# A change to a kernel

A Trainium2 kernel in raw Bass. Each change is traced through the code before it is run; then its result is given, and at the end why.

## The inputs

From the reference program:

~~~python
kernel_name = 'mk_xattn_seq_d2_seqx_r4_294ca2'
~~~

The reference program's inputs, by name, type and shape:

~~~text
x: float32 [16, 112, 320]
ctx_768: float32 [16, 375, 192]
L0_xattn_Wq: float32 [320, 320]
L0_xattn_Wk: float32 [192, 320]
L0_xattn_Wv: float32 [192, 320]
L0_xattn_Wq_ca: float32 [4, 320]
L0_xattn_Wk_ca: float32 [192, 320]
L0_xattn_Wv_ca: float32 [192, 320]
L0_xattn_Wout: float32 [320, 320]
L0_xattn_b_out: float32 [320]
L1_xattn_Wq: float32 [320, 320]
L1_xattn_Wk: float32 [192, 320]
L1_xattn_Wv: float32 [192, 320]
L1_xattn_Wo: float32 [320, 320]
L1_xattn_bo: float32 [320]
~~~

## The kernel

This version passes the check below. Parts that the changes do not touch are left out, as marked.

~~~python
from contextlib import ExitStack
import concourse.bass as bass
from concourse import mybir
F32 = mybir.dt.float32
F32R = mybir.dt.float32r
ALU = mybir.AluOpType
ACT = mybir.ActivationFunctionType
AX = mybir.AxisListType.X
B, SQ, HID = 16, 112, 320
SK, CAD, NTOK = 375, 192, 4
SKE = SK - NTOK
SKP = SK + 1
H0, D0 = 8, 40
H1, D1 = 20, 16
KC, NKC = 125, 3
P = 128
SCALE0 = float(D0) ** -0.5
SCALE1 = float(D1) ** -0.5
KV_COLS = 1344
W_K0, W_K1, W_V0, W_V1 = 0, 320, 704, 1024
C_KV = 0
C_WQ0 = 2 * KV_COLS
C_WQ1 = C_WQ0 + 3 * HID
C_WO1 = C_WQ1 + 3 * HID
C_WO0 = C_WO1 + 3 * HID
C_ALL = C_WO0 + 3 * HID
SLOTS, LAG, GROUP = 7, 2, 4
G0, G1 = H0 // GROUP, H1 // GROUP
SLOT_L1 = 2
M_ROW0, M_ROW1 = 3 * D0, 3 * D1
ROWS1 = 64 + 3 * D1
DMAS_K0, DMAS_K1 = 9, 12
MT_BUFS = 4
UNITS = [
    ([("V1_0", -1)], [("q1T_0", -1)], [("V1_1", -1)], [("W2", 1), ("PV2", 0)]),
    ([("q1T_1", -1), ("V1_2", -1)], [("q1T_2", -1)], [("q0", 1)], [("N1a", -2), ("K1_0", 0)]),
    ([("K1_1", 0)], [("S3", 0)], [("N1b", -2), ("S2_0", 1)], [("S2_1", 1)]),
    ([("K1_2", 0)], [("K0_0", 1)], [("hn1T", -2)], [("K0_1", 1)]),
    ([("K0_2", 1)], [("N0", 0), ("p3T", 0)], [("out1", -2)], [("q0T_0", 1)]),
    ([("hn0T", 0), ("V0_0", 1)], [("q0T_1", 1)], [("out0", 0)], [("T2_0", 1)]),
    ([("x1T", 0), ("V0_1", 1)], [("T2_1", 1)], [("q1", 0)], [("V0_2", 1)]),
]
PHASES = range(4)
FIRST_UNITS = ["K0_0", "K0_1", "K0_2", "W2", "q0", "q0T_0", "q0T_1", "S2_0", "S2_1"]
FIRST_SLOTS = [
    ([], [], [], [("W2", 1)]),
    ([], [("T2_0", 0), ("T2_1", 0)], [("V0_0", 0), ("V0_1", 0), ("q0", 1)], [("V0_2", 0), ("PV2", 0), ("K1_0", 0)]),
]
ITERATIONS = range(0, B + 2)
def units_of(t, i, phase):
    units = FIRST_SLOTS if t == 0 and i < len(FIRST_SLOTS) else UNITS
    return [(name, t + off) for name, off in units[i][phase]
            if 0 <= t + off < B and not (off == 1 and t < 0)]
ORDER = [(name, 0) for name in FIRST_UNITS] + [
    u for t in ITERATIONS for i in range(SLOTS) for phase in PHASES for u in units_of(t, i, phase)]
AT = {u: n for n, u in enumerate(ORDER)}
SCORED = {}
for t in range(B + 1):
    first = SLOT_L1 if t < B else SLOT_L1 - 1
    for i in range(SLOTS):
        if i < SLOT_L1 and t < B:
            SCORED[t, i] = (0, t, i)
        elif t >= 1 and first <= i < first + G1:
            SCORED[t, i] = (1, t - 1, i - first)
GROUPS = list(SCORED.values())
NUMBER = {g: n for n, g in enumerate(GROUPS)}
def filled(name, b):
    return AT[name, b] + 1
def bank(name, b):
    return AT[name, b] % 2
def drained(name, b):
    return AT[name, b] // 2 + 1
def scored_at(t, i, before=0):
    n = SLOTS * t + i - before
    return SCORED.get((n // SLOTS, n % SLOTS))
def heads_of(g):
    layer, _, k = g
    return range(GROUP * k, GROUP * k + GROUP)
def xattn_kernel(nc, xT, xpad, ctxT, caS, caT, w_all, w_ca, wqT, bd96, consts, bias, out):
    g_rows = nc.dram_tensor("g_rows", [B, 3, 32, HID], F32, kind="Internal").ap()
    with ExitStack() as ctx:
        def sb(name, shape, dt=F32):
            return ctx.enter_context(nc.sbuf_tensor(name, shape, dt))
        def sem(name):
            return ctx.enter_context(nc.semaphore(name))
        WH = sb("WH", [P, C_ALL], F32R)
        WL = sb("WL", [P, C_ALL], F32R)
        arena = sb("arena", [P, 4928])
        stage = sb("stage", [P, 4, NKC, SKP])
        PT = arena[:, 0:2688].rearrange("p (s k n) -> p s k n", s=2, k=NKC)
        prob2 = arena[:, 2688:3584].rearrange("p (h k) -> p h k", h=H0)
        prob2T = arena[:, 3584:4480].rearrange("p (h q) -> p h q", h=H0)
        hs1T = arena[:, 4480:4928].rearrange("p (c q) -> p c q", c=4)
        k1_hi, k1_lo, k0_hi, k0_lo = (stage[:, i] for i in range(4))
        k0_stack = sb("k0_stack", [P, H0, SKP], F32R)
        k1_stack = [sb(f"k1_stack{i}", [P, H1 // 2, SKP], F32R) for i in range(2)]
        v0 = sb("v0", [P, NKC, H0 * 64])
        v1 = [sb(f"v1_{i}", [P, NKC, H1 * 32]) for i in range(2)]
        ctx_raw = sb("ctx_raw", [P, 2, SKP])
        ctx_hi = [sb(f"ctx_hi{i}", [P, 2, SKP], F32R) for i in range(2)]
        ctx_lo = [sb(f"ctx_lo{i}", [P, SKP], F32R) for i in range(2)]
        x_raw = sb("x_raw", [P, 3, SQ])
        x_hi = sb("x_hi", [P, 3, SQ], F32R)
        x_lo = sb("x_lo", [P, 2, SQ], F32R)
        qn = sb("qn", [SQ, H1 * 64], F32R)
        q0T = sb("q0T", [P, H0, SQ], F32R)
        q1T = sb("q1T", [P, H1 // 2, 2, SQ], F32R)
        odd_rows = sb("odd_rows", [P, 1])
        xp = sb("xp", [SQ, H0 * 64])
        act_hi = sb("act_hi", [P, 3, SQ], F32R)
# ... lines 111 to 128 left out
        one = cst[:, 160:161]
# ... lines 130 to 140 left out
        p3w = sb("p3w", [SQ, 3, H0 * NTOK])
        p3T = sb("p3T", [96, SQ], F32R)
        negmax3 = sb("negmax3", [SQ, H0])
        sum3 = sb("sum3", [SQ, H0])
# ... lines 145 to 153 left out
        def weight_part(i, whole):
            if i in (1, 3):
                kv = whole[:, C_KV:C_WQ0].rearrange("p (c n) -> p c n", c=2)
                return kv[:, :, W_K0:W_K0 + HID] if i == 1 else kv[:, :, W_K1:KV_COLS]
            at = {0: C_WQ0, 2: C_WQ1, 4: C_WO0, 5: C_WO1}[i]
            return whole[:, at:at + 3 * HID].unsqueeze(1)
# ... lines 160 to 170 left out
        bankS = ctx.enter_context(nc.psum_tensor("bankS", [P, 2, 512], F32))
        bankST = ctx.enter_context(nc.psum_tensor("bankST", [P, NKC, 512], F32))
        bankO = ctx.enter_context(nc.psum_tensor("bankO", [P, 512], F32))
        bankX = [ctx.enter_context(nc.psum_tensor(f"bankX{i}", [P, 512], F32)) for i in range(2)]
# ... lines 175 to 202 left out
        xp_loaded = sem("xp_loaded")
        k0_stacked = sem("k0_stacked")
        k1_stacked = [sem(f"k1_stacked{i}") for i in range(2)]
        k1_stacked_pool = [sem(f"k1_stacked_pool{i}") for i in range(2)]
# ... lines 207 to 225 left out
        w2_expanded = sem("w2_expanded")
        x_split = sem("x_split")
        ctx_split = sem("ctx_split")
        xb_ready = sem("xb_ready")
        x1b_ready = sem("x1b_ready")
# ... lines 231 to 243 left out
        x_chain = sem("x_chain")
        ctx_chain = sem("ctx_chain")
        splits = {u: n for n, u in enumerate(u for u in ORDER if u[0] in ("hn0T", "x1T", "hn1T"))}
        recips = {u: n for n, u in enumerate(u for u in ORDER if u[0] in ("N0", "N1a", "N1b"))}
        def k1_moves(b, r):
            nch = 3 if r < 4 else 2
            moves = []
            for part, src in enumerate((k1_lo, k1_hi, k1_hi)):
                to = 64 * (r % 2) + D1 * part
                moves.append((k1_stack[b % 2][to:to + D1, r // 2:r // 2 + 4 * (nch - 1) + 1:4, :].bitcast(F32),
                              src[D1 * r:D1 * r + D1, 0:nch, :]))
            return moves
        block = ctx.enter_context(nc.Block())
        @block.sync
        def _(sp):
# ... lines 259 to 262 left out
            def load_weights(i):
                sp.dma_start(raw_weights[i], weight_part(i, w_all)).then_inc(w_loaded[i], 16)
            def load_x(b):
                if b > 0:
                    sp.wait_ge(x_split, b)
                    sp.wait_ge(ca_split, b)
                    sp.wait_ge(unit_filled, filled("W2", b - 1))
                sp.dma_start(x_raw[:, :, :].rearrange("p c q -> p (c q)").unsqueeze(1), xT_cols[:, b:b + 1, :])\
                    .then_inc(x_loaded, 16)
                sp.dma_start(ca_raw[:, :].unsqueeze(1), caS_cols[:, b:b + 1, :]).then_inc(ca_loaded, 16)
            def load_ctx(b):
                if b > 0:
                    sp.wait_ge(ctx_split, b)
                sp.dma_start(ctx_raw[:, :, :].rearrange("p c n -> p (c n)").unsqueeze(1), ctx_cols[:, b:b + 1, :])\
                    .then_inc(ctx_loaded, 16)
            def load_xp(b):
                if b > 0:
                    sp.wait_ge(xb_ready, b)
                    sp.wait_ge(unit_filled, filled("PV2", b - 1))
                sp.dma_start(xp[:, :].unsqueeze(1), xp_cols[:, b:b + 1, :]).then_inc(xp_loaded, 16)
            def stack_k0(b, rs):
                if b == 0:
                    sp.wait_ge(zeroed, 2)
                else:
                    sp.wait_ge(st_done, NUMBER[0, b - 1, 1] + 1)
                sp.wait_ge(bank_drained[bank("K0_2", b)], drained("K0_2", b))
                for r in rs:
                    nch = 3 if r < 2 else 2
                    for part, src in enumerate((k0_lo, k0_hi, k0_hi)):
                        to = D0 * part
                        sp.dma_start(k0_stack[to:to + D0, r:r + 3 * (nch - 1) + 1:3, :].bitcast(F32),
                                     src[D0 * r:D0 * r + D0, 0:nch, :]).then_inc(k0_stacked, 16)
            def stack_k1(b, rs):
                if b < 2:
                    sp.wait_ge(zeroed, 5)
                else:
                    sp.wait_ge(st_done, NUMBER[1, b - 2, G1 - 1] + 1)
                sp.wait_ge(bank_drained[bank("K1_2", b)], drained("K1_2", b))
                for r in rs:
                    for dst, src in k1_moves(b, r):
                        sp.dma_start(dst, src).then_inc(k1_stacked[b % 2], 16)
            sp.dma_start(cst[:, :], consts).then_inc(const_loaded, 16)
            load_weights(1)
            load_ctx(0)
            sp.dma_start(bd[:, :, :], bd96).then_inc(bd_loaded, 16)
            load_x(0)
            load_weights(0)
            load_weights(4)
            load_weights(3)
            load_xp(0)
            load_weights(2)
            load_weights(5)
            sp.dma_start(bias_sb[:, :, :], bias).then_inc(bias_loaded, 16)
            load_ctx(1)
            load_x(1)
            stack_k0(0, range(3))
            for m in range(4):
                sp.wait_ge(g_split, m + 1)
                for j in range(2):
                    rows = slice(4 * (2 * m + j), 4 * (2 * m + j) + 4)
                    for part, src in enumerate((g_lo, g_hi, g_hi)):
                        sp.dma_start(g_rows[:, part, rows, :],
                                     src[64 * j:64 * j + 64, m, :].bitcast(F32)).then_inc(g_stored, 16)
            for t in ITERATIONS:
                if t < B:
                    if t > 0:
                        sp.wait_ge(unit_filled, filled("out0", t - 1))
                    else:
                        sp.wait_ge(g_stored, 16 * 24)
                    sp.dma_start(gst[:, :].bitcast(F32), g_rows[t].rearrange("a r n -> (a r) n"))\
                        .then_inc(g_loaded, 16)
                if t + 2 < B:
                    load_x(t + 2)
                    load_ctx(t + 2)
                if 0 < t < B:
                    stack_k1(t, range(4))
                if t + 1 < B:
                    load_xp(t + 1)
                    stack_k0(t + 1, range(3))
                if t == 0:
                    stack_k1(0, range(4))
                if 0 <= t - 2:
                    sp.wait_ge(bank_drained[bank("out1", t - 2)], drained("out1", t - 2))
                    sp.dma_start(out[t - 2], x1b[t % 2][:, :]).then_inc(out_stored[t % 2], 16)
            for i in range(2):
                sp.wait_ge(out_stored[i], 16 * (B // 2))
        @block.gpsimd
        def _(pool):
            def rounded(hi, src):
                rows, cols = src.shape
                return nc.gpsimd.tensor_tensor(hi, src, one[0:rows, :].broadcast_to((rows, cols)), ALU.mult)
            def split_ca(b):
                pool.wait_ge(ca_loaded, 16 * (b + 1))
                if b > 0:
                    pool.wait_ge(unit_filled, filled("S2_1", b - 1))
                else:
                    pool.wait_ge(ctx_split, 1)
                rounded(ca_st[:, :], ca_raw[:, :]).then_inc(ca_rounded, 1)
                pool.wait_ge(ca_rounded, b + 1)
                nc.gpsimd.tensor_tensor(ca_st[32:64, :], ca_raw[32:64, :], ca_st[32:64, :].bitcast(F32),
                                        ALU.subtract).then_inc(ca_split, 1)
            def split_x(b):
                pool.wait_ge(x_loaded, 16 * (b + 1))
                pool.wait_ge(ca_split, b + 1)
                if b > 0:
                    pool.wait_ge(unit_filled, filled("q0", b - 1))
                rounded(x_hi[:, :, :].rearrange("p c q -> p (c q)"),
                        x_raw[:, :, :].rearrange("p c q -> p (c q)")).then_inc(x_chain, 1)
                pool.wait_ge(x_chain, 2 * b + 1)
                nc.gpsimd.tensor_tensor(x_lo[:, :, :], x_raw[:, 0:2, :], x_hi[:, 0:2, :].bitcast(F32),
                                        ALU.subtract).then_inc(x_chain, 1)
                pool.wait_ge(x_chain, 2 * b + 2)
                nc.gpsimd.tensor_tensor(x_hi[64:128, 2, :], x_raw[64:128, 2, :],
                                        x_hi[64:128, 2, :].bitcast(F32), ALU.subtract).then_inc(x_split, 1)
            def split_ctx(b):
                pool.wait_ge(ctx_loaded, 16 * (b + 1))
                if b > 0:
                    pool.wait_ge(x_split, b + 1)
                    pool.wait_ge(w2_expanded, b + 1)
                if b >= 2:
                    pool.wait_ge(unit_filled, filled("V1_2", b - 2))
                hi, lo = ctx_hi[b % 2], ctx_lo[b % 2]
                rounded(hi[:, :, :].rearrange("p c n -> p (c n)"),
                        ctx_raw[:, :, :].rearrange("p c n -> p (c n)")).then_inc(ctx_chain, 1)
                pool.wait_ge(ctx_chain, 2 * b + 1)
                nc.gpsimd.tensor_tensor(lo[:, :], ctx_raw[:, 0, :], hi[:, 0, :].bitcast(F32),
                                        ALU.subtract).then_inc(ctx_chain, 1)
                pool.wait_ge(ctx_chain, 2 * b + 2)
                nc.gpsimd.tensor_tensor(hi[64:128, 1, :], ctx_raw[64:128, 1, :],
                                        hi[64:128, 1, :].bitcast(F32), ALU.subtract).then_inc(ctx_split, 1)
            def expand_w2(b):
                pool.wait_ge(bank_drained[bank("W2", b)], drained("W2", b))
                pool.wait_ge(x_split, b + 1)
                nc.gpsimd.tensor_tensor(
                    w2bd[:, :, :], w2s[:, :].bitcast(F32).unsqueeze(1).broadcast_to((96, H0, SQ)),
                    mask96.unsqueeze(2).broadcast_to((96, H0, SQ)), ALU.mult).then_inc(w2_expanded, 1)
            def normalise2(b):
                pool.wait_ge(rsum2_done, b + 1)
                pool.wait_ge(w2_expanded if b == 0 else ctx_split, b + 1)
                nc.gpsimd.tensor_tensor(prob2[0:SQ], prob2[0:SQ],
                                        rsum2[:, :].unsqueeze(2).broadcast_to((SQ, H0, SQ)),
                                        ALU.mult).then_inc(prob2_ready, 1)
            def add_bias1(b):
                pool.wait_ge(bank_drained[bank("out0", b)], drained("out0", b))
                if b >= 2:
                    pool.wait_ge(out_stored[b % 2], 16 * (b // 2))
                nc.gpsimd.tensor_tensor(x1b[b % 2][:, :], x1[:, :], bias_sb[:, 1, :], ALU.add)\
                    .then_inc(x1b_ready, 1)
            def add_bias0(b):
                pool.wait_ge(xp_loaded, 16 * (b + 1))
                if b == 0:
                    pool.wait_ge(bias_loaded, 16)
                else:
                    pool.wait_ge(bank_drained[bank("out0", b - 1)], drained("out0", b - 1))
                nc.gpsimd.tensor_tensor(
                    xb[:, :].rearrange("p (h d) -> p h d", h=H0),
                    xp[:, :].rearrange("p (h d) -> p h d", h=H0)[:, :, 0:D0],
                    bias_sb[:, 0, :].rearrange("p (h d) -> p h d", h=H0), ALU.add).then_inc(xb_ready, 1)
            def stack_k1(b, rs):
                if b >= 2:
                    pool.wait_ge(st_done, NUMBER[1, b - 2, G1 - 1] + 1)
                pool.wait_ge(bank_drained[bank("K1_2", b)], drained("K1_2", b))
                for r in rs:
                    for dst, src in k1_moves(b, r):
                        pool.dma_start(dst, src).then_inc(k1_stacked_pool[b % 2], 16)
            nc.gpsimd.memset(qn[:, :].bitcast(F32), 0.0).then_inc(zeroed, 1)
            nc.gpsimd.memset(k0_stack[:, :, :].bitcast(F32), 1.0).then_inc(zeroed, 1)
            nc.gpsimd.memset(odd_rows[:, :], 1.0).then_inc(q1T_zeroed, 1)
            pool.wait_ge(q1T_zeroed, 1)
            nc.gpsimd.memset(odd_rows[0:64, :], 0.0).then_inc(q1T_zeroed, 1)
            pool.wait_ge(const_loaded, 16)
            split_ctx(0)
            split_ca(0)
            split_x(0)
            expand_w2(0)
            pool.wait_ge(w2_expanded, 1)
            pool.wait_ge(gq_done, 4)
            nc.gpsimd.memset(v0[:, :, :], 0.0).then_inc(v_cleared, 1)
            pool.wait_ge(v_cleared, 1)
            nc.gpsimd.memset(v0[:, :, :].rearrange("p k (h d) -> p k h d", d=64)[:, :, :, D0:D0 + 1], 1.0)\
                .then_inc(zeroed, 1)
            split_ca(1)
            split_x(1)
            pool.wait_ge(x_split, 2)
            add_bias0(0)
            normalise2(0)
            for t in ITERATIONS:
                if t + 1 < B:
                    expand_w2(t + 1)
                    split_ctx(t + 1)
                if t == 0:
                    pool.wait_ge(ctx_split, 2)
                    nc.gpsimd.memset(q1T[:, :, :, :].bitcast(F32), 0.0).then_inc(q1T_cleared, 1)
                    nc.gpsimd.memset(k1_stack[1][:, :, :].bitcast(F32), 1.0).then_inc(zeroed, 1)
                    pool.wait_ge(g_stored, 16 * 24)
                    nc.gpsimd.memset(k1_stack[0][:, :, :].bitcast(F32), 1.0).then_inc(zeroed, 1)
                    pool.wait_ge(w_split, 6)
                    for i in range(2):
                        nc.gpsimd.memset(v1[i][:, :, :], 0.0).then_inc(v_cleared, 1)
                        pool.wait_ge(v_cleared, 2 + i)
                        nc.gpsimd.memset(v1[i][:, :, :].rearrange("p k (h d) -> p k h d", d=32)[:, :, :, D1:D1 + 1],
                                         1.0).then_inc(zeroed, 1)
                if t == 0:
                    normalise2(1)
                if t < B:
                    stack_k1(t, range(4, 8))
                if 0 < t < B - 1:
                    normalise2(t + 1)
                if t < B:
                    add_bias1(t)
                if t + 1 < B:
                    add_bias0(t + 1)
                if t + 2 < B:
                    split_ca(t + 2)
                    split_x(t + 2)
        @block.scalar
        def _(act):
            def round_weights(i):
                act.wait_ge(w_loaded[i], 16)
                nc.scalar.activation(weight_part(i, WH), raw_weights[i], ACT.Copy).then_inc(w_rounded, 1)
            def round_g(m):
                act.wait_ge(g_done, m + 1)
                nc.scalar.activation(g_hi[:, m, :], g_banks[m][:, 0:HID], ACT.Copy)\
                    .then_inc(g_rounded, 1)
            def exps(g):
                layer, b, k = g
                n = NUMBER[g]
                dst = PT[:, n % 2]
                act.wait_ge(st_done, n + 1)
                if n >= 2:
                    act.wait_ge(pv_done, n - 1)
                elif n == 1:
                    act.wait_ge(w_split, parts_split[2])
                if layer == 0:
                    nc.scalar.activation(dst[0:KC, 0:2, :], bankST[0:KC, 0:2, 0:GROUP * SQ], ACT.Exp)
                    nc.scalar.activation(dst[0:KC - NTOK, 2, :], bankST[0:KC - NTOK, 2, 0:GROUP * SQ], ACT.Exp)\
                        .then_inc(exp_done, 1)
                else:
                    nc.scalar.activation(dst[0:KC], bankST[0:KC, :, 0:GROUP * SQ], ACT.Exp).then_inc(exp_done, 1)
            def place_m(g):
                layer, b, k = g
                n = NUMBER[g]
                src = mT[:, n % MT_BUFS, :].bitcast(F32)
                act.wait_ge(mT_copied, n + 1)
                if layer == 0:
                    act.dma_start(q0T[M_ROW0:M_ROW0 + 1, GROUP * k:GROUP * k + GROUP, :].bitcast(F32),
                                  src.unsqueeze(1)).then_inc(m0_placed, 16)
                else:
                    act.dma_start(q1T[M_ROW1:M_ROW1 + 1, 2 * k:2 * k + 2, :, :].bitcast(F32),
                                  src.unsqueeze(1)).then_inc(m1_placed, 16)
            def exps2(b, half):
                act.wait_ge(max2_done, 2 * b + half + 1)
                X = bankX[bank(f"S2_{half}", b)]
                for h in range(4 * half, 4 * half + 4):
                    last = nc.scalar.activation(prob2[0:SQ, h, :], X[0:SQ, (h % 4) * SQ:(h % 4 + 1) * SQ], ACT.Exp,
                                                bias=negmax2[:, h:h + 1], accum_out=sum2[:, h:h + 1])
                last.then_inc(bank_drained[bank(f"S2_{half}", b)], 1)
            def unit(name, b):
                X = bankX[bank(name, b)]
                free = bank_drained[bank(name, b)]
                kind, _, i = name.partition("_")
                i = int(i or 0)
                if kind in ("out0", "out1", "N0", "N1a", "N1b"):
                    return
                if kind == "S2":
                    exps2(b, i)
                    return
                if kind == "S3":
                    act.wait_ge(bank_drained[bank("S3", b)], drained("S3", b))
                    nc.scalar.activation(p3[:, :, :], p3[:, :, :], ACT.Exp).then_inc(exp3_done, 1)
                    return
                act.wait_ge(unit_filled, filled(name, b))
                if kind == "K1":
                    if i == 0 and b >= 1:
                        act.wait_ge(k1_stacked[(b - 1) % 2], 16 * DMAS_K1 * ((b - 1) // 2 + 1))
                        act.wait_ge(k1_stacked_pool[(b - 1) % 2], 16 * DMAS_K1 * ((b - 1) // 2 + 1))
                    rows = P if i < 2 else 64
                    nc.scalar.activation(k1_hi[0:rows, i, :].bitcast(F32R), X[0:rows, 0:SKP], ACT.Copy)\
                        .then_inc(k1_rounded, 1)
                elif kind == "K0":
                    if i == 0 and b >= 1:
                        act.wait_ge(k0_stacked, 16 * DMAS_K0 * b)
                    rows = 120 if i < 2 else 80
                    nc.scalar.activation(k0_hi[0:rows, i, :].bitcast(F32R), X[0:rows, 0:SKP], ACT.Copy)\
                        .then_inc(k0_rounded, 1)
                elif kind == "V0":
                    if i == 0 and b == 0:
# ... lines 550 to 563 left out
                elif kind == "q0":
                    if b == 0:
                        act.wait_ge(zeroed, 1)
                    dst = qn[:, 0:H0 * 120].rearrange("p (h a d) -> p h a d", h=H0, a=3)[:, :, 0:3:2, :]
                    src = X[0:SQ, 0:HID].rearrange("p (h d) -> p h d", h=H0).unsqueeze(2)
                    nc.scalar.activation(dst, src.broadcast_to((SQ, H0, 2, D0)), ACT.Copy, scale=SCALE0)\
                        .then_inc(q0_rounded, 1)
                elif kind == "q1":
                    dst = qn[:, :].rearrange("p (h a d) -> p h a d", h=H1, a=4)[:, :, 0:3:2, :]
                    src = X[0:SQ, 0:HID].rearrange("p (h d) -> p h d", h=H1).unsqueeze(2)
                    nc.scalar.activation(dst, src.broadcast_to((SQ, H1, 2, D1)), ACT.Copy, scale=SCALE1)\
                        .then_inc(q1_rounded, 1)
                elif kind == "q0T":
                    if b >= 1:
                        act.wait_ge(st_done, NUMBER[0, b - 1, i] + 1)
                    nc.scalar.activation(q0T[0:M_ROW0, 4 * i:4 * i + 4, :].rearrange("p h q -> p (h q)"),
                                         X[0:M_ROW0, 0:4 * SQ], ACT.Copy).then_inc(free, 1)
                elif kind == "q1T":
                    g = 4 if i < 2 else 2
                    if b == 0:
                        act.wait_ge(q1T_cleared, 1)
                    else:
                        act.wait_ge(st_done, NUMBER[1, b - 1, min(2 * i + 1, G1 - 1)] + 1)
                    nc.scalar.activation(q1T[0:64, 4 * i:4 * i + g, 0, :],
                                         X[0:64, 0:g * SQ].rearrange("p (h q) -> p h q", h=g), ACT.Copy)\
                        .then_inc(q1T_rounded, 1)
                elif kind == "W2":
                    if b >= 1:
                        act.wait_ge(w2_expanded, b)
                    nc.scalar.activation(w2s[:, :], X[0:96, 0:SQ], ACT.Copy, scale=SCALE0).then_inc(w2_rounded, 1)
                elif kind == "T2":
                    nc.scalar.activation(prob2T[0:SQ, 4 * i:4 * i + 4, :].rearrange("p h q -> p (h q)"),
                                         X[0:SQ, 0:4 * SQ], ACT.Copy).then_inc(free, 1)
                elif kind == "PV2":
                    nc.scalar.activation(hs1T.rearrange("p c q -> p (c q)"), X[:, 0:4 * SQ], ACT.Copy)\
                        .then_inc(free, 1)
                elif kind in ("hn0T", "hn1T", "x1T"):
                    nc.scalar.activation(act_hi[:, 0:2, :].rearrange("p c q -> p (c q)"), X[:, 0:2 * SQ], ACT.Copy)
                    nc.scalar.activation(act_hi[0:64, 2, :], X[0:64, 2 * SQ:3 * SQ], ACT.Copy)\
                        .then_inc(t_rounded, 1)
                elif kind == "p3T":
                    nc.scalar.activation(p3T[:, :], X[0:96, 0:SQ], ACT.Copy).then_inc(free, 1)
            def round_p3(b):
                act.wait_ge(p3_ready, b + 1)
                src = p3[:, :, :].rearrange("p h n -> p (h n)").unsqueeze(1)
                nc.scalar.activation(p3w[:, 0:3:2, :].bitcast(F32R), src.broadcast_to((SQ, 2, H0 * NTOK)), ACT.Copy)\
                    .then_inc(p3_rounded, 1)
            act.dma_start(caT_sb[:, :, :], caT).then_inc(w_ca_loaded, 16)
            act.dma_start(wca, w_ca).then_inc(w_ca_loaded, 16)
            act.dma_start(wqT_sb, wqT).then_inc(w_qT_loaded, 16)
            round_weights(1)
            round_weights(0)
            for i in range(3):
                unit(f"K0_{i}", 0)
            unit("W2", 0)
            unit("q0", 0)
            for m in range(4):
                round_g(m)
            unit("q0T_0", 0)
            unit("q0T_1", 0)
            unit("S2_0", 0)
            unit("S2_1", 0)
            round_weights(3)
            round_weights(2)
            for t in ITERATIONS:
                for i in range(SLOTS):
                    late, before = scored_at(t, i, LAG), scored_at(t, i, 1)
                    for u in units_of(t, i, 0):
                        unit(*u)
                    if late:
                        exps(late)
                    for u in units_of(t, i, 1):
                        unit(*u)
                    if before:
                        place_m(before)
                    if i == 3 and t < B:
                        round_p3(t)
                    for phase in (2, 3):
                        for u in units_of(t, i, phase):
                            unit(*u)
                    if (t, i) == (0, 1):
                        round_weights(4)
                        round_weights(5)
        @block.vector
        def _(dve):
            def split_weights(i):
                dve.wait_ge(w_rounded, parts_split[i])
                nc.vector.tensor_tensor(weight_part(i, WL), raw_weights[i], weight_part(i, WH).bitcast(F32),
                                        ALU.subtract).then_inc(w_split, 1)
            def drain_token_products(n):
                for dst in (k2bd, v2bd)[n:n + 1]:
                    dve.wait_ge(token_done, n + 1)
                    for c in range(3):
                        rows = P if c < 2 else 64
                        src = bankST[0:rows, n, c * 64:c * 64 + 64]
                        heads = slice(first_head[c], last_head[c])
                        nh = last_head[c] - first_head[c]
                        last = nc.vector.tensor_tensor(
                            dst[0:rows, c, 0:nh, :], src.unsqueeze(1).broadcast_to((rows, nh, B * NTOK)),
                            mask3[0:rows, c, heads].unsqueeze(2).broadcast_to((rows, nh, B * NTOK)), ALU.mult)
                    last.then_inc(token_drained, 1)
            def drain_query_keys(m):
                dve.wait_ge(gq_done, m + 1)
                nc.vector.tensor_scalar(gq[:, m, :].rearrange("p (b h k) -> p h b k", b=B, h=H0),
                                        gq_banks[m].rearrange("p (h b k) -> p h b k", h=H0, b=B), SCALE0, None,
                                        ALU.mult).then_inc(gq_drained, 1)
            def split_g(m):
                dve.wait_ge(g_rounded, m + 1)
                nc.vector.tensor_tensor(g_lo[:, m, :], g_banks[m][:, 0:HID], g_hi[:, m, :],
                                        ALU.subtract).then_inc(g_split, 1)
            def scaled_lo(dst, src, scale, hi):
                return nc.vector.scalar_tensor_tensor(out=dst, in0=src, scalar=scale, in1=hi, op0=ALU.mult,
                                                      op1=ALU.subtract)
            def maximum(g, pair):
                layer, b, k = g
                n = NUMBER[g]
                keys = SKE if layer == 0 else SK
                dve.wait_ge(scores_done, 2 * n + pair + 1)
                nc.vector.tensor_reduce(negmax[:, n % 2, 2 * pair:2 * pair + 2], bankS[0:SQ, :, 0:keys], axis=AX,
                                        op=ALU.max, negate=True).then_inc(max_done, 1)
            def copy_mT(g):
                n = NUMBER[g]
                dve.wait_ge(mT_done, n + 1)
                nc.vector.tensor_copy(mT[:, n % MT_BUFS, :], bank_mT).then_inc(mT_copied, 1)
            def copy_o(g):
                layer, b, k = g
                n = NUMBER[g]
                dve.wait_ge(pv_done, n + 1)
                if layer == 0:
                    dst, src = o0T[:, 2 * k:2 * k + 2, :].rearrange("p c q -> p (c q)"), bankO[:, 0:2 * SQ]
                else:
                    at = (2 + n % 2) * SQ
                    dst, src = o1T[:, k, :], bankO[:, at:at + SQ]
                nc.vector.tensor_copy(dst, src).then_inc(o_copied, 1)
            def normalised(name, b, dst, X, heads, width, d, rec, ready):
                dve.wait_ge(unit_filled, filled(name, b))
                src = X[0:SQ, 0:heads * width].rearrange("p (h w) -> p h w", h=heads)
                nc.vector.reciprocal(rec.unsqueeze(2), src[:, :, d:d + 1]).then_inc(rec_done, 1)
                dve.wait_ge(rec_done, recips[name, b] + 1)
                nc.vector.tensor_tensor(dst.rearrange("p (h d) -> p h d", h=heads), src[:, :, 0:d],
                                        rec.unsqueeze(2).broadcast_to((SQ, heads, d)), ALU.mult)\
                    .then_inc(bank_drained[bank(name, b)], 1)
            def unit(name, b):
                X = bankX[bank(name, b)]
                free = bank_drained[bank(name, b)]
                kind, _, i = name.partition("_")
# ... lines 710 to 739 left out
                elif kind == "S2":
                    dve.wait_ge(unit_filled, filled(name, b))
                    nc.vector.tensor_reduce(negmax2[:, 4 * i:4 * i + 4],
                                            X[0:SQ, 0:4 * SQ].rearrange("p (h k) -> p h k", h=4), axis=AX,
                                            op=ALU.max, negate=True).then_inc(max2_done, 1)
                elif kind == "S3":
                    dve.wait_ge(unit_filled, filled(name, b))
                    sc = X[0:SQ, 0:H0 * NTOK].rearrange("p (h k) -> p h k", h=H0)
# ... lines 748 to 750 left out
                    nc.vector.tensor_tensor(p3[:, :, :], sc,
                                            negmax3[:, :].unsqueeze(2).broadcast_to((SQ, H0, NTOK)), ALU.add)\
                        .then_inc(free, 1)
                elif kind == "N0":
                    normalised(name, b, hn0[:, :], X, H0, 64, D0, r0[:, :], hn0_ready)
                elif kind == "N1a":
                    normalised(name, b, hn1[:, 0:16 * D1], X, 16, 32, D1, r1[:, 0:16], hn1_ready)
                elif kind == "N1b":
                    normalised(name, b, hn1[:, 16 * D1:HID], X, 4, 32, D1, r1[:, 16:20], hn1_ready)
                elif kind == "out0":
# ... lines 761 to 765 left out
                elif kind in ("hn0T", "hn1T", "x1T"):
# ... lines 767 to 770 left out
                    nc.vector.tensor_tensor(act_hi[64:128, 2, :], X[0:64, 2 * SQ:3 * SQ],
                                            act_hi[0:64, 2, :].bitcast(F32), ALU.subtract).then_inc(free, 1)
                elif kind == "out1":
                    dve.wait_ge(unit_filled, filled(name, b))
                    y = x1b[b % 2]
                    dve.wait_ge(x1b_ready, b + 1)
                    nc.vector.tensor_tensor(y[:, :], X[0:SQ, 0:HID], y[:, :], ALU.add).then_inc(free, 1)
            def reciprocal2(b):
                dve.wait_ge(bank_drained[bank("S2_0", b)], drained("S2_0", b))
                dve.wait_ge(bank_drained[bank("S2_1", b)], drained("S2_1", b))
                nc.vector.reciprocal(rsum2[:, :], sum2[:, :]).then_inc(rsum2_done, 1)
            def normalise3(b):
                dve.wait_ge(exp3_done, b + 1)
                nc.vector.reduce_sum(sum3[:, :], p3[:, :, :], axis=AX).then_inc(p3_vec, 1)
                dve.wait_ge(p3_vec, 3 * b + 2)
                nc.vector.reciprocal(rsum3[:, :], sum3[:, :]).then_inc(p3_vec, 1)
                dve.wait_ge(p3_vec, 3 * b + 3)
                nc.vector.tensor_tensor(p3[:, :, :], p3[:, :, :],
                                        rsum3[:, :].unsqueeze(2).broadcast_to((SQ, H0, NTOK)), ALU.mult)\
                    .then_inc(p3_ready, 1)
            def split_p3(b):
                dve.wait_ge(p3_rounded, b + 1)
                nc.vector.tensor_tensor(p3w[:, 1, :].bitcast(F32R), p3[:, :, :].rearrange("p h n -> p (h n)"),
                                        p3w[:, 0, :], ALU.subtract).then_inc(p3_split, 1)
# ... lines 795 to 805 left out
            for m in range(4):
                split_g(m)
            unit("S2_0", 0)
            unit("S2_1", 0)
            for t in ITERATIONS:
                for i in range(SLOTS):
                    g, before, late = scored_at(t, i), scored_at(t, i, 1), scored_at(t, i, LAG)
                    if g:
                        maximum(g, 0)
                    for u in units_of(t, i, 0):
                        unit(*u)
                    if before:
                        copy_mT(before)
                    if i == 4 and t + 1 < B:
                        reciprocal2(t + 1)
# ... lines 821 to 844 left out
        def _(pe):
            pe.wait_ge(const_loaded, 16)
            def warm_up():
                pe.wait_ge(zeroed, 1)
                zeros = qn[:, 0:512].bitcast(F32)
                for _ in range(4):
                    nc.tensor.matmul(bankO[:, :], zeros[:, 0:P], zeros, start=True, stop=True)
            def token_products():
                pe.wait_ge(w_ca_loaded, 32)
                for n in range(2):
                    for c in range(3):
                        m = P if c < 2 else 64
                        for a in range(2):
                            k = P if a == 0 else 64
                            last = nc.tensor.matmul(bankST[0:m, n, c * 64:c * 64 + 64],
                                                    wca[0:k, a, n * HID + c * P:n * HID + c * P + m],
                                                    caT_sb[0:k, a, :], start=(a == 0), stop=(a == 1))
                    last.then_inc(token_done, 1)
            spans = [(0, 0, 4, True, False), (1, 3, 4, False, True), (1, 4, 7, True, False), (2, 6, 7, False, True),
                     (2, 7, 8, True, True)]
            def query_keys(m):
                if m == 0:
                    pe.wait_ge(w_qT_loaded, 16)
                    pe.wait_ge(token_drained, 1)
                for c, h0, h1, start, stop in spans:
                    k = P if c < 2 else 64
                    cols = slice(h0 * B * NTOK, h1 * B * NTOK)
                    keys = k2bd[0:k, c, h0 - first_head[c]:h1 - first_head[c], :].rearrange("p h n -> p (h n)")
                    last = nc.tensor.matmul(gq_banks[m][:, cols], wqT_sb[0:k, c, m * P:m * P + P], keys,
                                            start=start, stop=stop)
                last.then_inc(gq_done, 1)
# ... lines 876 to 890 left out
            def in_parts(dst, passes):
                for n, (lhs, rhs) in enumerate(passes):
                    last = nc.tensor.matmul(dst, lhs, rhs, start=(n == 0), stop=(n == len(passes) - 1))
                return last
            def unit(name, b):
                X = bankX[bank(name, b)]
# ... lines 897 to 913 left out
                elif kind in ("V0", "V1"):
# ... lines 915 to 920 left out
                    last = in_parts(X[0:KC, 0:HID], [
                        (hi[:, 0, k], WH[:, a]), (lo[:, k], WH[:, a]), (hi[:, 0, k], WL[:, a]),
                        (hi[:, 1, k], WH[:, c]), (hi[:, 1, k], WL[:, c])])
                elif kind in ("q0", "q1", "out0", "out1"):
                    if kind == "q0":
                        pe.wait_ge(x_split, b + 1)
                        if b == 0:
                            pe.wait_ge(w_split, parts_split[0])
# ... lines 929 to 934 left out
                    elif kind == "out0":
                        pe.wait_ge(bank_drained[bank("hn0T", b)], drained("hn0T", b))
                        pe.wait_ge(bank_drained[bank("p3T", b)], drained("p3T", b))
                        pe.wait_ge(g_loaded, 16 * (b + 1))
                        if b == 0:
# ... lines 940 to 949 left out
                    if kind == "out0":
                        passes.append((p3T[:, :], gst[:, :]))
                    last = in_parts(X[0:SQ, 0:HID], passes)
                elif kind == "q0T":
# ... lines 954 to 966 left out
                elif kind in ("hn0T", "hn1T", "x1T"):
                    src, of = {"hn0T": (hn0, "N0"), "hn1T": (hn1, "N1b"), "x1T": (x1, "out0")}[kind]
                    pe.wait_ge(bank_drained[bank(of, b)], drained(of, b))
                    if kind == "hn1T":
                        pe.wait_ge(bank_drained[bank("N1a", b)], drained("N1a", b))
                    for c in range(3):
                        m = P if c < 2 else 64
                        last = nc.tensor.transpose(X[0:m, c * SQ:c * SQ + SQ], src[:, c * P:c * P + m],
                                                   ident[0:SQ, 0:SQ])
                elif kind in ("N0", "N1a", "N1b"):
                    layer, k = {"N0": (0, 1), "N1a": (1, 3), "N1b": (1, 4)}[kind]
                    pe.wait_ge(o_copied, NUMBER[layer, b, k] + 1)
                    cols = [o0T[:, c, :] for c in range(4)] if layer == 0 else [
                        o1T[:, c, :] for c in (range(4) if kind == "N1a" else (4,))]
                    for c, src in enumerate(cols):
                        last = nc.tensor.transpose(X[0:SQ, P * c:P * c + P], src, ident[:, :])
                elif kind == "p3T":
                    pe.wait_ge(p3_split, b + 1)
                    last = nc.tensor.transpose(X[0:96, 0:SQ], p3w[:, :, :].rearrange("p a n -> p (a n)"),
# ... lines 986 to 1006 left out
                elif kind == "PV2":
# ... lines 1008 to 1010 left out
                    for h in range(H0):
                        last = nc.tensor.matmul(X[64 * (h % 2):64 * (h % 2) + 64, (h // 2) * SQ:(h // 2 + 1) * SQ],
                                                xp[:, 64 * h:64 * h + 64], prob2T[0:SQ, h, :],
                                                start=True, stop=True)
                elif kind == "S3":
                    pe.wait_ge(bank_drained[bank("PV2", b)], drained("PV2", b))
                    if b == 0:
# ... lines 1018 to 1022 left out
            def scores(g, pair):
# ... lines 1024 to 1029 left out
                if pair == 0 and layer == 0:
                    if k == 0:
                        pe.wait_ge(k0_stacked, 16 * DMAS_K0 * (b + 1))
                    pe.wait_ge(bank_drained[bank(f"q0T_{k}", b)], drained(f"q0T_{k}", b))
                if pair == 0 and layer == 1:
# ... lines 1035 to 1047 left out
            def transpose_m(g, attended):
                n = NUMBER[g]
                pe.wait_ge(max_done, 2 * n + 2)
                if n > 0:
                    pe.wait_ge(mT_copied, n)
                else:
                    pe.wait_ge(g_split, 4)
                if attended > 0:
                    pe.wait_ge(o_copied, attended)
                nc.tensor.transpose(bank_mT, negmax[:, n % 2, :], ident[0:SQ, 0:SQ]).then_inc(mT_done, 1)
# ... lines 1058 to 1119 left out
            for m in range(4):
                out_values(m)
            unit("q0T_0", 0)
            unit("q0T_1", 0)
            unit("S2_0", 0)
            unit("S2_1", 0)
            attended = transposed = 0
            for t in ITERATIONS:
                for i in range(SLOTS):
                    g, before, late = scored_at(t, i), scored_at(t, i, 1), scored_at(t, i, LAG)
                    if g:
                        scores(g, 0)
                    for u in units_of(t, i, 0):
                        unit(*u)
                    if late:
                        shifted_scores(late)
                    if before:
                        transpose_m(before, attended)
                        transposed = NUMBER[before] + 1
                    for u in units_of(t, i, 1):
                        unit(*u)
# ... lines 1141 to 1149 left out
def kernel(x, ctx_768, L0_xattn_Wq, L0_xattn_Wk, L0_xattn_Wv, L0_xattn_Wq_ca, L0_xattn_Wk_ca, L0_xattn_Wv_ca,
# ... lines 1151 to 1155 left out
    def rows3(w):
        return np.stack([w[..., 0:128, :], w[..., 128:256, :],
                         np.concatenate([w[..., 256:320, :]] * 2, axis=-2)], axis=-2)
# ... lines 1159 to 1168 left out
    caS = np.ascontiguousarray(np.tile(ca[:, :, indices], (1, 3 * H0, 1)))
# ... lines 1170 to 1172 left out
    def kv(rows):
        w = np.zeros((128, KV_COLS), f)
        for at, m in ((W_K0, L0_xattn_Wk), (W_K1, L1_xattn_Wk), (W_V0, L0_xattn_Wv), (W_V1, L1_xattn_Wv)):
            w[:, at:at + HID] = np.asarray(m)[rows]
        return w
    first, rest = np.arange(128), np.tile(np.arange(128, 192), 2)
# ... lines 1179 to 1206 left out
    args = [nc.dram_tensor(n, a.shape, mybir.dt.from_np(a.dtype), kind="ExternalInput").ap()
            for n, a in arrays.items()]
    out = nc.dram_tensor("out", (B, SQ, HID), F32, kind="ExternalOutput").ap()
# ... lines 1210 to 1213 left out
~~~

## The check

Each version is built for the chip and then run in the instruction-level simulator with its race detector on. The run must end, and the outputs must be finite and agree with the reference within bounds. A version can fail by a data race, a semaphore race, a deadlock, NaN or inf, wrong values, a read of memory that it has not written, or a refusal by the build. The simulator fills memory that was never written with NaN and refuses most reads of bytes that still belong to an earlier tile.

## Change 1, to the kernel above

~~~diff
--- before.py
+++ after.py
@@ -34,9 +34,9 @@
 UNITS = [
     ([("V1_0", -1)], [("q1T_0", -1)], [("V1_1", -1)], [("W2", 1), ("PV2", 0)]),
     ([("q1T_1", -1), ("V1_2", -1)], [("q1T_2", -1)], [("q0", 1)], [("N1a", -2), ("K1_0", 0)]),
-    ([("K1_1", 0)], [("S3", 0)], [("N1b", -2), ("S2_0", 1)], [("S2_1", 1)]),
+    ([("K1_1", 0)], [("S3", 0), ("S2_0", 1)], [("N1b", -2)], [("S2_1", 1)]),
     ([("K1_2", 0)], [("K0_0", 1)], [("hn1T", -2)], [("K0_1", 1)]),
-    ([("K0_2", 1)], [("N0", 0), ("p3T", 0)], [("out1", -2)], [("q0T_0", 1)]),
+    ([("K0_2", 1)], [("p3T", 0), ("N0", 0)], [("out1", -2)], [("q0T_0", 1)]),
     ([("hn0T", 0), ("V0_0", 1)], [("q0T_1", 1)], [("out0", 0)], [("T2_0", 1)]),
     ([("x1T", 0), ("V0_1", 1)], [("T2_1", 1)], [("q1", 0)], [("V0_2", 1)]),
 ]
@@ -334,16 +334,14 @@
                 if t + 2 < B:
                     load_x(t + 2)
                     load_ctx(t + 2)
-                if 0 < t < B:
-                    stack_k1(t, range(4))
                 if t + 1 < B:
                     load_xp(t + 1)
                     stack_k0(t + 1, range(3))
-                if t == 0:
-                    stack_k1(0, range(4))
                 if 0 <= t - 2:
                     sp.wait_ge(bank_drained[bank("out1", t - 2)], drained("out1", t - 2))
                     sp.dma_start(out[t - 2], x1b[t % 2][:, :]).then_inc(out_stored[t % 2], 16)
+                if t < B:
+                    stack_k1(t, range(4))
             for i in range(2):
                 sp.wait_ge(out_stored[i], 16 * (B // 2))
         @block.gpsimd
@@ -404,6 +402,8 @@
                                         ALU.mult).then_inc(prob2_ready, 1)
             def add_bias1(b):
                 pool.wait_ge(bank_drained[bank("out0", b)], drained("out0", b))
+                if b + 2 < B:
+                    pool.wait_ge(x_split, b + 3)
                 if b >= 2:
                     pool.wait_ge(out_stored[b % 2], 16 * (b // 2))
                 nc.gpsimd.tensor_tensor(x1b[b % 2][:, :], x1[:, :], bias_sb[:, 1, :], ALU.add)\
@@ -464,17 +464,20 @@
                                          1.0).then_inc(zeroed, 1)
                 if t == 0:
                     normalise2(1)
-                if t < B:
+                if 0 < t < B:
                     stack_k1(t, range(4, 8))
                 if 0 < t < B - 1:
                     normalise2(t + 1)
-                if t < B:
-                    add_bias1(t)
                 if t + 1 < B:
                     add_bias0(t + 1)
                 if t + 2 < B:
                     split_ca(t + 2)
                     split_x(t + 2)
+                if t == 0:
+                    pool.wait_ge(k0_stacked, 16 * DMAS_K0 * 2)
+                    stack_k1(0, range(4, 8))
+                if t < B:
+                    add_bias1(t)
         @block.scalar
         def _(act):
             def round_weights(i):
@@ -632,10 +635,10 @@
                         unit(*u)
                     if late:
                         exps(late)
+                    if before:
+                        place_m(before)
                     for u in units_of(t, i, 1):
                         unit(*u)
-                    if before:
-                        place_m(before)
                     if i == 3 and t < B:
                         round_p3(t)
                     for phase in (2, 3):
~~~

### Trace

1. The hunks, in the diff's order.
- `UNITS` slot 2: `S2_0(t+1)` moves before `N1b`. Slot 4: `p3T` moves before `N0`. Both alter `AT`, hence `bankX` parity.
- Sync: `stack_k1(t, range(4))` becomes the last work of each iteration, on `k1_stack` and `k1_stacked`.
- `add_bias1`: added `x_split >= b + 3`.
- Pool loop: `add_bias1` moves behind `add_bias0` and `split_x`. At t=0 the pool half of `stack_k1` moves there too, behind `k0_stacked >= 288`.
- Scalar: `place_m(before)` precedes the phase 1 units.

2. Bank arithmetic in slot 2. Take `K1_1` at index n. S3 is n+1, S2_0 n+2, N1b n+3 and S2_1 n+4, so S2_1 now shares a bank with S2_0. `bank`, `filled` and `drained` all derive from `AT`, and `exps2` increments its own bank through `last.then_inc(bank_drained[...])`. `reciprocal2` waits on each half by name. For t<2 N1b is absent and the halves alternate again. The counts stay consistent.

3. Could S2_0 in phase 1 deadlock? Its bank predecessor is K1_1, handled in phase 0 by ACT and DVE. ACT runs S3 (which waits on the DVE drain), then exps2 (which waits on `max2_done`). DVE runs S3, then S2_0. ca_split(t+1) comes from the Pool tail of t-1, and w2_expanded(t+1) needs slot 0's W2 and `x_split` at t+2, from `split_x(t+1)`. No cycle appears in the printed waits.

4. Could the earlier `exps2` overwrite live `prob2`? T2_1(t) is issued on PE in iteration t-1 slot 6 (for b=0, slot 1 of t=0), before S2_0(t+1). By the Trainium skill's PSUM page, matmuls complete in program order, and ACT follows S2_0's fill through DVE. That orders the read first. `sum2` was consumed through reciprocal2, normalise2 and T2 before that.

5. p3T before N0: K0_2 is n, p3T n+1 and N0 n+2. ACT drains p3T and DVE drains N0; `recips` keeps its order because no N unit crosses another. Can PE block at `pe.wait_ge(p3_split, b + 1)` while DVE waits for N0? Only if `split_p3` stands after DVE's slot 4 phase 1. `round_p3` is issued by ACT in slot 3, but the DVE call lies in the omitted lines, so this stays an open point.

6. Sync order. At t=1, stack_k0(2) needs K0_2(2) from slot 4, no out is due, and stack_k1(1) needs K1_2(1) from slot 3. At t=7, out[5] needs slot 4 and stack_k1(7) follows. At t=15 the k0 block is skipped. ACT's K1_0(t+1) overwrites `k1_hi` only after both `k1_stacked` waits, in the next iteration's slot 1. stack_k0 has its own `st_done` and drain waits, so it inherits nothing from the moved block.

7. Pool at t=0. add_bias0(1) needs xp_loaded 32 and out0(0) in slot 5. split_ca(2) and split_x(2) need S2_1(1) and q0(1). The value 288 equals 16·9·2 from stack_k0(0) and stack_k0(1), and SP issues the latter before waiting for anything from this Pool tail. stack_k0(2) cannot contribute early: ACT's K0_0(2) itself waits for 288. The pool half of stack_k1(0) then releases K1_0(1) at t=1. The `k1_stack[0]` memset still precedes those DMAs, with intervening waits.

8. Is the added x_split value attainable? `split_x(t + 2)` raises x_split to t+3 just before `add_bias1(t)`. For t=0 that is 3, for t=13 it is 16; b=14 skips the wait. out_stored at b=2 asks for 16, from out[0] in the same SP iteration, which depends on out1 in slot 4, whose x1b_ready came two iterations earlier. This closes.

9. Is `x1` read too late? add_bias1(t) reads it, and DVE out0(t+1) rewrites it. Formerly xb_ready(t+1) followed add_bias1 on Pool; now it precedes it. Unless another chain orders them, the guard must be a direct x1b_ready wait. The five omitted lines of DVE's out0 have room for one but do not print it. `out1` waits on x1b_ready directly.

10. place_m earlier: PE's transpose_m and DVE's copy_mT both precede phase 1, so the wait is met. At slot 0, group (1,·,4) writes q1T pairs 8–9 while q1T_0 writes pairs 0–3. Row 120 of q0T is outside rows 0:120. Other targets were rounded in earlier slots.

11. No printed line gives a failure. The riskiest access is add_bias1's later read of `x1`, which the printed lines do not close; add_bias1's own write to x1b is closed by `out_stored`. The residual risks are the unseen out0 guard and the split_p3 position. A pass is the likelier outcome.

Verdict before the run: it passes the check (chance of passing: 73 in 100).

### Result

The version passed the check. It also gave the right result on a Trainium2 chip.

## Why change 1 passed

A near version failed with a data race:

~~~text
RaceCondition: Serialization hazard (Pool instruction with Q7 core 0 reading SBUF partitions 64-79 then Pool instruction with Q7 core 4 reading SBUF partitions 64-79): the earlier instruction is Pool instruction #45 and engine Pool is only synchronized with Pool instructions through #44 when the current instruction issues; two Q7 cores both reading, or both writing, the same 16 SBUF partitions at the same time can corrupt data and hang the Pool engine (seen on trn2 hardware). Make the Pool engine wait for the earlier instruction's completion before it issues the current one.
Earlier instruction:
[cut]
~~~

From that version to this one:

~~~diff
--- before.py
+++ after.py
@@ -403,4 +403,6 @@
             def add_bias1(b):
                 pool.wait_ge(bank_drained[bank("out0", b)], drained("out0", b))
+                if b + 2 < B:
+                    pool.wait_ge(x_split, b + 3)
                 if b >= 2:
                     pool.wait_ge(out_stored[b % 2], 16 * (b // 2))
~~~

The easiest break is on Pool, where `add_bias1(t)` now directly follows `split_x(t + 2)` from t=1 (at t=0 a `k0_stacked` wait and DMA issues stand between). `split_x` ends with `x_hi[64:128, 2, :]`. Its start partition is 64, so Q7 core 0 reads partitions 64-79. `add_bias1` reads `x1[:, :]` and `bias_sb[:, 1, :]` from partition 0, so core 4 reads 64-79. Pool program order does not synchronise the cores.

The last op of `split_x(t + 2)` raises `x_split` to t+3, exactly what `pool.wait_ge(x_split, b + 3)` demands. The near version lacks only this wait. Its message gives core 0 then core 4 on partitions 64-79, with Pool synchronised through #44 but not #45. The cut message does not name the pair, but the only differing line is a wait in front of `add_bias1`, and the next Pool compute, in `expand_w2`, has its own `x_split` wait, so the pair is that final subtraction and `add_bias1`.

Before the change, `split_x(t + 2)` was followed by `expand_w2(t + 2)`, whose `pool.wait_ge(x_split, b + 1)` also asks t+3. For b=14 and 15 no `split_x` precedes in the same iteration, so skipping the wait is sound.

The rule comes from the message and the settled core counting. The Trainium skill's GPSIMD page supports the missing barrier between cores.

The trace in hindsight. The forecast was right, but the trace missed the real risk. Step 8 came nearest: it recounted 3 at t=0 and 16 at t=13 correctly, yet asked only whether the value is attainable, not what the wait orders.
Step 11 ranks the risks wrongly, though the printed lines indeed do not settle the `x1` read: "The riskiest access is add_bias1's later read of `x1`, which the printed lines do not close". The riskiest is core 4 on partitions 64-79 after core 0 of `split_x`, and the printed `x_split` wait closes it.
Step 9's "must be a direct x1b_ready wait" is a guess on omitted lines, as is step 5's `split_p3` position. The pass shows both doubts harmless in the simulator, without showing which lines close them. Steps 2, 6, 7 and 10 recount correctly.

To carry over. When Pool compute calls are reordered, compare the start partitions of each call with those of the earlier calls that Pool has not waited for; where they differ, such as 64 then 0, and both read, or both write, overlapping ranges, find a Pool wait that covers the earlier instruction's completion, or an explicit drain.
